# A change to a kernel

A Trainium2 kernel in raw Bass. Each change is traced through the code before it is run; then its result is given, and at the end why.

## The inputs

From the reference program:

~~~python
kernel_name = 'mk_adj_resnorm_d1_adj_r2_44ead8'
_drawn_inputs = setup_inputs
def setup_inputs(seed: int=0):
    np.random.seed(seed)
    _w = jnp.asarray
    def _rec_inputs():
        import jax
        import jax.numpy as jnp
        _gk = jax.random.key(seed)
        x = -1.394e-06 + 0.9999 * jax.random.normal(jax.random.fold_in(_gk, 1), (4096, 256), jnp.float32)
        _a = jax.random.bernoulli(jax.random.fold_in(_gk, 2), 0.000976562, (4096, 4096))
        _a = jnp.logical_or(_a, jnp.swapaxes(_a, -1, -2))
        _a = jnp.logical_or(_a, jnp.eye(4096, dtype=bool))
        adj = _a
        return (x, adj)
    x, adj = _rec_inputs()
    def _L0_gnn_setup():
        import jax, jax.numpy as jnp
        import numpy as np
        import math
        N = 4096
        D_IN = 256
        LOCAL_D = 256
        GLOBAL_D = 256
        key = jax.random.key(seed)
        ks = jax.random.split(key, 16)
        s = 1.0 / math.sqrt(D_IN)
        adj = jax.random.bernoulli(ks[0], 0.01, (N, N))
        adj = adj | jnp.eye(N, dtype=bool)
        return {'adj_matrix': adj, 'x': jax.random.normal(ks[1], (N, D_IN), jnp.float32), 'masked_x': jax.random.normal(ks[2], (N, D_IN), jnp.float32), 'Wlq': jax.random.normal(ks[3], (D_IN, LOCAL_D), jnp.float32) * s, 'Wlk': jax.random.normal(ks[4], (D_IN, LOCAL_D), jnp.float32) * s, 'Wlv': jax.random.normal(ks[5], (D_IN, D_IN), jnp.float32) * s, 'blv': jax.random.normal(ks[6], (D_IN,), jnp.float32) * 0.01, 'Wgq': jax.random.normal(ks[7], (D_IN, GLOBAL_D), jnp.float32) * s, 'Wgk': jax.random.normal(ks[8], (D_IN, GLOBAL_D), jnp.float32) * s, 'Wgv': jax.random.normal(ks[9], (D_IN, D_IN), jnp.float32) * s, 'bgv': jax.random.normal(ks[10], (D_IN,), jnp.float32) * 0.01, 'Wes': jax.random.normal(ks[11], (D_IN, 1), jnp.float32) * s, 'Wev': jax.random.normal(ks[12], (D_IN, D_IN), jnp.float32) * s, 'bev': jax.random.normal(ks[13], (D_IN,), jnp.float32) * 0.01}
    _L0_gnn_all = _L0_gnn_setup()
    _L0_gnn_in = {k: v for k, v in _L0_gnn_all.items() if k in ('masked_x', 'Wlq', 'Wlk', 'Wlv', 'blv', 'Wgq', 'Wgk', 'Wgv', 'bgv', 'Wes', 'Wev', 'bev')}
    del _L0_gnn_all
    return {'x': x, 'adj': adj, 'L0_gnn_masked_x': _L0_gnn_in['masked_x'], 'L0_gnn_Wlq': _L0_gnn_in['Wlq'], 'L0_gnn_Wlk': _L0_gnn_in['Wlk'], 'L0_gnn_Wlv': _L0_gnn_in['Wlv'], 'L0_gnn_blv': _L0_gnn_in['blv'], 'L0_gnn_Wgq': _L0_gnn_in['Wgq'], 'L0_gnn_Wgk': _L0_gnn_in['Wgk'], 'L0_gnn_Wgv': _L0_gnn_in['Wgv'], 'L0_gnn_bgv': _L0_gnn_in['bgv'], 'L0_gnn_Wes': _L0_gnn_in['Wes'], 'L0_gnn_Wev': _L0_gnn_in['Wev'], 'L0_gnn_bev': _L0_gnn_in['bev']}
def setup_inputs(seed=0):
    import zlib
    import numpy as np
    out = dict(_drawn_inputs(seed))
    spreads = {}
    factors = {'L0_gnn_blv': 8.0,
     'L0_gnn_Wgq': 8.0,
     'L0_gnn_Wgk': 8.0,
     'L0_gnn_Wgv': 50.544,
     'L0_gnn_bgv': 64.0,
     'L0_gnn_bev': 64.0}
    for name, (base, spread) in spreads.items():
        noise = np.random.default_rng([zlib.crc32(name.encode()), seed]).standard_normal(out[name].shape)
        drawn = base * np.exp(spread * noise) if base else spread * noise
        out[name] = jnp.asarray(drawn.astype(out[name].dtype))
    for name, factor in factors.items():
        out[name] = (out[name] * factor).astype(out[name].dtype)
    return out
~~~

## The kernel

This version passes the check below. Parts that the changes do not touch are left out, as marked.

~~~python
import concourse.bass as bass
from concourse import mybir
from concourse.alu_op_type import AluOpType as ALU
from contextlib import ExitStack
FP32 = mybir.dt.float32
F32R = mybir.dt.float32r
U8 = mybir.dt.uint8
ACT = mybir.ActivationFunctionType
AX = mybir.AxisListType.X
P = 128
N = 4096
D = 256
DC = D // P
KT = N // P
QB = 256
NB = N // QB
QT = QB // P
GK = 4
GW = GK * QB
GB = KT // GK
RING = 11
NG = NB * GB
VW = D + 2
EW = D + 2
ES = 2
EO = D + 4
OW = D + 1
LAG_EXP = 9
LAG_PV = 10
LW = 512
NL = N // LW
SCALE = 1.0 / 16.0
MASKED = -1e9
SQ = 32
NQ = P // SQ
EPS = 1e-5
def held_apart(eng, count, passed):
    if not isinstance(count, int):
        eng.sem_inc(passed, 1)
def build(nc, x, xT, mxT, mx, mask, w, out):
    ctx = ExitStack()
    with ctx:
        def sb(name, shape, dt, to=ctx):
            return to.enter_context(nc.sbuf_tensor(name, shape, dt))
        def pb(name, shape, to=ctx):
            return to.enter_context(nc.psum_tensor(name, shape, FP32))
        def sem(name):
            return ctx.enter_context(nc.semaphore(name))
        q_dram = nc.dram_tensor("queries", (NB, P, DC, QB), FP32, kind="Internal").ap()
        e_dram = nc.dram_tensor("self_values", (NB, P, QT, EO), FP32, kind="Internal").ap()
        rows_dram = nc.dram_tensor("biased_rows", (2, P, QT, D), FP32, kind="Internal").ap()
# ... lines 52 to 72 left out
def prologue(nc, sb, pb, sem, xT, mxT, w, mask, q_dram, e_dram, k_hi, k_lo, v_hi, v_lo, g_val, blv, one, consts,
             q_raw, q_in, mask_in, q_loaded, q_hi_done, q_split, mask_loaded):
    WARM = 3
    XS = 4
    AHEAD = 2
    own = ExitStack()
    with own:
        stage = sb("stage", [P, XS, DC, LW], FP32, own)
# ... lines 81 to 103 left out
        m_ps = pb("m_ps", [P, DC, D], own)
        g_ps = pb("g_ps", [P, 512], own)
        e_ps = pb("e_ps", [P, 2, 512], own)
        wlv_in, blv_in = sem("wlv_in"), sem("blv_in")
        lqk_in, global_in, self_in = sem("lqk_in"), sem("global_in"), sem("self_in")
        LB = LW // QB
        x_staged = [sem(f"x_staged_{n}") for n in range(XS)]
        first_staged = [sem(f"first_staged_half_{n}") for n in range(4)]
        bias_moved, second_low = sem("bias_moved"), sem("second_low")
        first_high, second_high, third_low = sem("first_high"), sem("second_high"), sem("third_low")
        m_staged = [sem("m_staged_even"), sem("m_staged_odd")]
        tidy = sem("tidy")
        wlv_split, wev_split = sem("wlv_split"), sem("wev_split")
        mm_made, mm_hi_done, mm_split = sem("mm_made"), sem("mm_hi_done"), sem("mm_split")
        key_hi, first_low, key_lo = sem("key_hi"), sem("first_low"), sem("key_lo")
# ... lines 119 to 128 left out
        LT = LW // P
        HL = NL // 2
        def pieces(eng, body):
            body(0, 0)
            body(1, 1)
            with eng.Fori(1, HL) as u:
                body(2 * u, 0)
                body(2 * u + 1, 1)
        def place(k):
            return 2 * (k % 2) + k // 2
        def made_values(i, k):
            return v_ps[:, i % 3, place(k)] if i % 3 < 2 else e_ps[:, k % 2, D * (k // 2):D * (k // 2 + 1)]
        def in_places(i):
            if i % 3 == 2:
                return e_ps[:].rearrange("p m (n d) -> p n m d", d=D)
            return v_ps[:, i % 3].rearrange("p (m n) d -> p n m d", m=2)
        def in_pairs(a):
            return a.rearrange("p (n m) d -> p n m d", m=2)
        def inner(i):
            return not isinstance(i, int) or i >= 0
        def prologue_sync(sp):
# ... lines 150 to 152 left out
            def wide(name):
                return w[name].rearrange("(a n) -> a n", a=1).broadcast_to([P, D])
            def square(name):
                return w[name].rearrange(rows, p=P)
            for n in range(4):
                half = slice(QB * (n % 2), QB * (n % 2 + 1))
                sp.dma_start(stage[:, n // 2, :, half], xs[:, n // 2, :, half]).then_inc(first_staged[n], 16)
            weights = {3: [(wlq[:], square("WlqT"), lqk_in), (wlk[:], square("WlkT"), lqk_in)],
                       4: [(wgk[:], square("Wgk"), global_in), (wgq[:], square("WgqT"), global_in)],
                       5: [(wgv[:], square("Wgv"), global_in), (wev[:, :, ES:EW], square("Wev"), self_in)],
                       6: [(wev[:, 0, 0:1], w["Wes"][0:P, :], self_in), (wev[:, 1, 0:1], w["Wes"][P:D, :], self_in)],
                       7: [(bgv[:], wide("bgv"), global_in), (bev[:, ES:EW], wide("bev"), self_in), (blv[:], wide("blv"), blv_in)]}
            for i in range(2, NL):
                if i == XS:
                    sp.wait_ge(first_low, 2)
                    sp.wait_ge(v_made, 1)
                if i == XS + 1:
# ... lines 170 to 172 left out
                if i > XS + 1:
                    sp.wait_ge(key_lo, i - XS - 1)
                sp.dma_start(stage[:, i % XS], xs[:, i]).then_inc(x_staged[i % XS], 16)
                for to, array, done in weights.get(i, []):
                    sp.dma_start(to, array).then_inc(done, 16)
            def load_m(i, h):
                if inner(i - 2):
                    sp.wait_ge(m_lo_done, i - 1)
                    held_apart(sp, i, sp_aside)
                else:
                    sp.wait_ge(key_lo, NL - XS + h - 1)
                sp.dma_start(stage[:, h], ms[:, bass.ds(i, 1)].squeeze(1)).then_inc(m_staged[h], 16)
            def store(i):
                for n in range(2):
                    sp.wait_ge(q_taken, DC * i + n + 1)
                    held_apart(sp, i, sp_aside)
                    sp.dma_start(q_dram[bass.ds(LB * i, LB), :, n].rearrange("b p n -> p b n"),
                                 q_out[:, n].rearrange("p (b n) -> p b n", n=QB)).then_inc(q_stored[n], 16)
                    sp.wait_ge(e_done, LT * i + QT * (n + 1))
                    held_apart(sp, i, sp_aside)
                    sp.dma_start(e_dram[bass.ds(LB * i + n, 1)].squeeze(0), e_out[:, QT * n:QT * (n + 1)]).then_inc(e_stored[n], 16)
# ... lines 194 to 205 left out
                store(i)
        def prologue_scalar(act):
            rows = "(c p) n -> p c n"
            act.dma_start(wlv[:], w["Wlv"].rearrange(rows, p=P)).then_inc(wlv_in, 16)
            def keys_high(i):
                act.wait_ge(x_staged[i % XS], 16 * (i // XS + (i % XS > 1)))
                for c in range(DC):
                    nc.scalar.activation(k_hi[:, c, LW * i:LW * (i + 1)], stage[:, i % XS, c], ACT.Copy,
                                         accum_out=x_sum[:, c, i:i + 1]).then_inc(key_hi, 1)
            def values_high(i):
                act.wait_ge(v_made, i + 1)
                nc.scalar.activation(in_pairs(v_hi[:, LT * i:LT * (i + 1), 0:D]), in_places(i), ACT.Copy).then_inc(v_hi_done, 1)
            def half_high(i, n, done):
                act.wait_ge(first_staged[2 * i + n], 16)
                for c in range(DC):
                    nc.scalar.activation(k_hi[:, c, LW * i + QB * n:LW * i + QB * (n + 1)], stage[:, i, c, QB * n:QB * (n + 1)], ACT.Copy,
                                         accum_out=x_sum[:, c, i + NL * n:i + NL * n + 1]).then_inc(done, 1)
            act.wait_ge(wlv_in, 16)
            nc.scalar.activation(wlv_hi[:], wlv[:], ACT.Copy).then_inc(wlv_split, 1)
            half_high(0, 1, first_high)
            half_high(1, 0, second_high)
# ... lines 227 to 231 left out
            act.wait_ge(mm_made, 1)
            nc.scalar.activation(mm_hi[:], m_ps[:], ACT.Copy, scale=SCALE).then_inc(mm_hi_done, 1)
            for i in range(NL - AHEAD, NL - 1):
                values_high(i)
            def rows_high(i, h):
                act.wait_ge(m_staged[h], 8 * (i - h) + 16)
                if inner(i - 2):
                    act.wait_ge(e_made, LT * (i - 1))
                nc.scalar.activation(m_hi[h][:], stage[:, h], ACT.Copy).then_inc(m_hi_done, 1)
            def take_queries(i, c, before=True):
                act.wait_ge(q_made, DC * i + c + 1)
                if before:
                    act.wait_ge(q_stored[c], 16 * i)
                nc.scalar.activation(q_out[:, c], q_ps[:, c], ACT.Copy).then_inc(q_taken, 1)
            rows_high(0, 0)
            act.wait_ge(g_score_in, 1)
            act.wait_ge(self_in, 64)
            nc.scalar.activation(wev_hi[:], wev[:], ACT.Copy).then_inc(wev_split, 1)
            values_high(NL - 1)
            act.wait_ge(g_val_made, 1)
# ... lines 252 to 263 left out
            act.wait_ge(q_loaded, 16)
            nc.scalar.activation(q_in[:, 0, 0], q_raw[:], ACT.Copy).then_inc(q_hi_done, 1)
            for c in range(DC):
                take_queries(NL - 1, c)
        def prologue_gpsimd(pool):
            nc.gpsimd.memset(one[:], 1.0).then_inc(tidy, 1)
            nc.gpsimd.memset(consts[:], -0.5).then_inc(tidy, 1)
            nc.gpsimd.memset(bev[:, 0:ES], 0.0).then_inc(tidy, 1)
            nc.gpsimd.memset(e_out[:, :, EW:EO], 1.0).then_inc(tidy, 1)
            nc.gpsimd.memset(g_val[:, D:OW], 1.0).then_inc(tidy, 1)
        def prologue_vector(dve):
            nc.vector.memset(zeros[:], 0.0).then_inc(zeros_made, 1)
            dve.wait_ge(tidy, 5)
            nc.vector.tensor_copy(v_hi[:, :, D:VW], one[:, 0:2].unsqueeze(1).broadcast_to([P, KT, 2])).then_inc(tidy, 1)
            dve.wait_ge(wlv_in, 16)
            dve.wait_ge(wlv_split, 1)
            nc.vector.tensor_tensor(wlv_lo[:], wlv[:], wlv_hi[:], ALU.subtract).then_inc(wlv_split, 1)
            def half_low(i, n, high, count, done):
                half = slice(QB * n, QB * (n + 1))
                at = slice(LW * i + QB * n, LW * i + QB * (n + 1))
                dve.wait_ge(high, count)
                nc.vector.tensor_tensor(k_lo[:, :, at], stage[:, i, :, half], k_hi[:, :, at], ALU.subtract).then_inc(done, 1)
            half_low(0, 1, first_high, DC, first_low)
            half_low(1, 0, second_high, DC, second_low)
            half_low(0, 0, first_high, 2 * DC, first_low)
            half_low(1, 1, second_high, 2 * DC, second_low)
            def keys_low(i):
                at = slice(LW * i, LW * (i + 1))
                if i == 2:
                    for c, done in ((0, third_low), (1, key_lo)):
                        dve.wait_ge(key_hi, DC * (i - 2) + c + 1)
                        nc.vector.tensor_tensor(k_lo[:, c, at], stage[:, i, c], k_hi[:, c, at], ALU.subtract).then_inc(done, 1)
                    return
                dve.wait_ge(key_hi, DC * (i - 1))
                nc.vector.tensor_tensor(k_lo[:, :, at], stage[:, i % XS], k_hi[:, :, at], ALU.subtract).then_inc(key_lo, 1)
            def values_low(i):
                dve.wait_ge(v_hi_done, i + 1)
                at = slice(LT * i, LT * (i + 1))
                nc.vector.tensor_tensor(in_pairs(v_lo[:, at]), in_places(i), in_pairs(v_hi[:, at, 0:D]), ALU.subtract).then_inc(v_lo_done, 1)
            def rows_low(i, h):
                dve.wait_ge(m_hi_done, i + 1)
                if inner(i - 2):
                    dve.wait_ge(e_made, LT * (i - 1))
                nc.vector.tensor_tensor(m_lo[h][:], stage[:, h], m_hi[h][:], ALU.subtract).then_inc(m_lo_done, 1)
            for i in range(2, NL - 1):
                keys_low(i)
# ... lines 310 to 340 left out
            def self_bias(i, before=True):
                for t in range(LT):
                    dve.wait_ge(e_made, LT * i + t + 1)
                    if before and t % QT == 0:
                        dve.wait_ge(e_stored[t // QT], 16 * i)
                    nc.vector.tensor_tensor(e_out[:, t, 0:EW], e_ps[:, t % 2, 0:EW], bev[:], ALU.add).then_inc(e_done, 1)
# ... lines 347 to 358 left out
        def prologue_tensor(pe):
            def product(out, hi, lo, rhs_hi, rhs_lo):
                steps = [(c, a, b) for c in range(DC) for a, b in ((hi, rhs_hi), (hi, rhs_lo), (lo, rhs_hi))]
                for n, (c, a, b) in enumerate(steps):
                    last = nc.tensor.matmul(out, a(c), b(c), start=(n == 0), stop=(n == len(steps) - 1))
                return last
            def first_values():
                pe.wait_ge(first_staged[0], 16)
                pe.wait_ge(wlv_in, 16)
                for k in range(LT // 2):
                    for c in range(DC):
                        nc.tensor.matmul(made_values(0, k), stage[:, 0, c, P * k:P * (k + 1)], wlv[:, c],
                                         start=(c == 0), stop=(c == DC - 1))
                passes = [(k_hi, wlv_hi, wlv_split, 1), (k_hi, wlv_lo, wlv_split, 2), (k_lo, wlv_hi, first_low, 1)]
                pe.wait_ge(first_high, DC)
                for n, (keys, weights, done, count) in enumerate(passes):
                    pe.wait_ge(done, count)
                    for k in range(LT // 2, LT):
                        at = slice(k * P, (k + 1) * P)
                        for c in range(DC):
                            last = nc.tensor.matmul(made_values(0, k), keys[:, c, at], weights[:, c],
                                                    start=(n == 0 and c == 0), stop=(n == 2 and c == DC - 1))
                last.then_inc(v_made, 1)
            def values(i, tiles):
# ... lines 383 to 387 left out
                    if i > 2:
                        pe.wait_ge(v_lo_done, i - 2)
                for k in tiles:
                    if i == 1 and k % (LT // 2) == 0:
                        pe.wait_ge(second_low, 2 * k // LT + 1)
                    at = slice((LT * i + k) * P, (LT * i + k + 1) * P)
                    last = product(made_values(i, k), lambda c: k_hi[:, c, at], lambda c: k_lo[:, c, at],
# ... lines 395 to 431 left out
            def queries(i, h, j):
                if j == 0:
                    pe.wait_ge(m_hi_done, i + 1)
                    pe.wait_ge(m_lo_done, i + 1)
                if inner(i - 1):
                    pe.wait_ge(q_taken, DC * (i - 1) + j + 1)
                at = slice(P * j, P * (j + 1))
                product(q_ps[:, j], lambda c: mm_hi[:, c, at], lambda c: mm_lo[:, c, at],
                        lambda c: m_hi[h][:, c], lambda c: m_lo[h][:, c]).then_inc(q_made, 1)
            def self_values(i, h, t):
                at = slice(P * t, P * (t + 1))
                if inner(i - 1) or t >= 2:
                    pe.wait_ge(e_done, LT * i + t - 1)
                product(e_ps[:, t % 2, 0:EW], lambda c: m_hi[h][:, c, at], lambda c: m_lo[h][:, c, at],
                        lambda c: wev_hi[:, c], lambda c: wev_lo[:, c]).then_inc(e_made, 1)
            def body(i, h):
                for j in range(DC):
                    queries(i, h, j)
                    if inner(i - 1):
                        for t in range(2 * j, 2 * j + 2):
                            self_values(i, h, t)
                if not inner(i - 1):
                    pe.wait_ge(wev_split, 2)
                    for t in range(LT):
                        self_values(i, h, t)
# ... lines 457 to 461 left out
def attention(nc, sb, pb, sem, x, mx, mask, out, q_dram, e_dram, rows_dram, k_hi, k_lo, v_hi, v_lo, g_val, blv, one, consts,
              q_raw, q_in, end_rows_in, mask_in, q_loaded, q_hi_done, q_split, mask_loaded, first, last_stores, m_lo_done, q_taken, e_done):
    with ExitStack() as early:
        ring = sb("ring", [P, RING, GW], FP32, early)
    p_lo = sb("p_lo", [P, RING, GW], F32R)
    p_hi = sb("p_hi", [P, 2, GW], F32R)
    top = sb("top", [P, GW], FP32)
# ... lines 469 to 492 left out
    scores_ready, pv_done = sem("scores_ready"), sem("pv_done")
    slot_filled, masked, shifted = sem("slot_filled"), sem("masked"), sem("shifted")
    top_steps, max_found, max_spread = sem("top_steps"), sem("max_found"), sem("max_spread")
    top_turned, quads_made, quads_moved, peak_moved = sem("top_turned"), sem("quads_made"), sem("quads_moved"), sem("peak_moved")
    exp_done, hi_ready = sem("exp_done"), sem("hi_ready")
# ... lines 498 to 507 left out
    ahead_loaded, ahead_biased, ahead_stored = sem("ahead_loaded"), sem("ahead_biased"), sem("ahead_stored")
    end_steps, end_rstd_made, end_rows, end_stored = sem("end_steps"), sem("end_rstd_made"), sem("end_rows"), sem("end_stored")
    FREE_EARLY = 4
    TOPS = GB + 2
    STAT = 2 * QT
    LB = NB - 1
    HALVED = (0, GB * LB)
    HW = GW // 2
    halves = [slice(0, HW), slice(HW, GW)]
    END_HIGH = 7
    END_SELF = (NG - LAG_PV - 1) % RING
    def first_of(t, n):
        return (t - n) // GB if t >= n and (t - n) % GB == 0 and (t - n) // GB < NB else None
    x_end, mx_end = end_rows_in[:, 0], end_rows_in[:, 1]
    e_end = ring[:, END_SELF, 0:QT * EO].rearrange("p (t d) -> p t d", d=EO)
    sum_end = top[:, 0:QT * OW].rearrange("p (t d) -> p t d", d=OW)
    def high(g):
        return p_hi[:, g % 2] if g < NG - 2 else p_lo[:, (g - END_HIGH) % RING]
    def own_values(e):
        return e_in if e < LB else e_end
    def sums(e, t):
        return o_ps[:, t] if e < LB else s_ps[:, 0, 512 * t:512 * (t + 1)]
    rows = "(b t p) d -> b p t d"
    x_rows, mx_rows, out_rows = (a.rearrange(rows, t=QT, p=P) for a in (x, mx, out))
    block = nc.Block()
    with block:
        @block.sync
        def _(sp):
            first["sync"](sp)
            def mask_group(g):
                if g < NG:
                    b, j = divmod(g, GB)
                    sp.wait_ge(masked, g - 1)
                    sp.dma_start(mask_in[:, g % 2], mask[b, j // 2][:, GW * (j % 2):GW * (j % 2 + 1)]).then_inc(mask_loaded[g % 2], 16)
            def rows_in(e):
                if e > 0:
                    sp.wait_ge(merged, QT * e)
                sp.dma_start(mx_in[:], mx_rows[e] if e < LB - 1 else rows_dram[0]).then_inc(mx_loaded, 16)
            def x_in(e):
                if e > 0:
                    sp.wait_ge(y_stored, 16 * e)
                sp.dma_start(y_rows[:], x_rows[e] if e < LB - 1 else rows_dram[1]).then_inc(x_loaded, 16)
            def end_in():
                sp.wait_ge(pv_done, NG - LAG_PV)
                sp.dma_start(e_end, e_dram[LB]).then_inc(end_self_loaded, 16)
            def end_rows_loads():
                sp.wait_ge(scores_ready, GB * LB)
                sp.dma_start(x_end, x_rows[LB]).then_inc(end_loaded, 16)
                sp.dma_start(mx_end, mx_rows[LB]).then_inc(end_loaded, 16)
            for b in range(NB + 2):
# ... lines 558 to 581 left out
                    sp.dma_start(e_in[:], e_dram[b - 1]).then_inc(e_loaded, 16)
                mask_group(GB * b + 5)
                if b == 1:
                    sp.wait_ge(ahead_biased, 2)
                    sp.dma_start(rows_dram[0], mx_in[:]).then_inc(ahead_stored, 16)
                    sp.dma_start(rows_dram[1], y_rows[:]).then_inc(ahead_stored, 16)
                    mask_group(GB * b + 6)
                    sp.wait_ge(ahead_stored, 32)
                if 0 <= b - 1 < LB:
                    rows_in(b - 1)
                for j in range(7 if b == 1 else 6, GB + 2):
                    mask_group(GB * b + j)
            for t in range(QT):
                sp.wait_ge(end_rows, t + 1)
# ... lines 596 to 653 left out
            def weigh_all(p):
                if p in HALVED:
                    weigh(p, 0, GK // 2)
                    weigh(p, GK // 2, GK).then_inc(pv_done, 1)
                else:
                    weigh(p, 0, GK).then_inc(pv_done, 1)
# ... lines 660 to 673 left out
        def _(dve):
            first["vector"](dve)
            def mask_scores(g):
                j = g % GB
                dve.wait_ge(scores_ready, g + 1)
                dve.wait_ge(slot_filled, g + 1)
                dve.wait_ge(mask_loaded[g % 2], 16 * (g // 2 + 1))
                nc.vector.copy_predicated(ring[:, g % RING], mask_in[:, g % 2],
                                          s_ps[:, j % 2]).then_inc(masked, 1)
            def running_max(g):
                c, i = divmod(g, GB)
                dve.wait_ge(masked, g + 1)
                if g == 1:
                    for done, count in last_stores:
                        dve.wait_ge(done, count)
                if i == 1:
                    nc.vector.tensor_tensor(top[:], ring[:, (g - 1) % RING], ring[:, g % RING], ALU.max).then_inc(top_steps, 1)
                else:
                    dve.wait_ge(top_steps, TOPS * c + i - 1)
                    nc.vector.tensor_tensor(top[:], top[:], ring[:, g % RING], ALU.max).then_inc(top_steps, 1)
            def fold_early(c):
                dve.wait_ge(top_steps, TOPS * c + GB - 2)
                nc.vector.tensor_tensor(top[:, 0:2 * QB], top[:, 0:2 * QB], top[:, 2 * QB:4 * QB],
                                        ALU.max).then_inc(top_steps, 1)
            def fold_max(c):
                g = GB * (c + 1) - 1
                dve.wait_ge(masked, g + 1)
                for n in range(2):
                    dve.wait_ge(top_steps, TOPS * c + GB - 1 + n)
                    nc.vector.tensor_tensor(top[:, 0:2 * QB], top[:, 0:2 * QB], ring[:, g % RING, halves[n]],
                                            ALU.max).then_inc(top_steps, 1)
                dve.wait_ge(top_steps, TOPS * c + GB + 1)
                nc.vector.tensor_tensor(top[:, 0:QB], top[:, 0:QB], top[:, QB:2 * QB], ALU.max).then_inc(top_steps, 1)
            def find_max(c):
                dve.wait_ge(top_steps, TOPS * (c + 1))
                nc.vector.transpose(top[:, QB:2 * QB], top[:, 0:QB]).then_inc(top_turned, 1)
                dve.wait_ge(top_turned, c + 1)
                nc.vector.tensor_reduce(quads[:, 0], top[:, QB:2 * QB].rearrange("p (b k) -> p b k", k=SQ),
                                        AX, ALU.max).then_inc(quads_made, 1)
                dve.wait_ge(quads_made, c + 1)
                for a in range(1, NQ):
                    nc.vector.tensor_reduce(quads[0:SQ, a], quads[SQ * a:SQ * (a + 1), 0].unsqueeze(2), AX, ALU.max).then_inc(quads_moved, 1)
                dve.wait_ge(quads_moved, (NQ - 1) * (c + 1))
                nc.vector.tensor_reduce(peak[0:SQ], quads[0:SQ].rearrange("p a b -> p b a"), AX, ALU.max).then_inc(max_found, 1)
                dve.wait_ge(max_found, c + 1)
                for a in range(1, NQ):
                    nc.vector.tensor_reduce(peak[SQ * a:SQ * (a + 1)], peak[0:SQ].unsqueeze(2), AX, ALU.max).then_inc(peak_moved, 1)
            def spread_max(c):
                dve.wait_ge(peak_moved, (NQ - 1) * (c + 1))
                if c > 1:
                    dve.wait_ge(shifted, GB * (c - 1))
                nc.vector.transpose(spread[:, QB * (c % 2):QB * (c % 2 + 1)].rearrange("p (b k) -> p b k", k=SQ),
                                    peak[:].unsqueeze(2).broadcast_to([P, QB // SQ, SQ])).then_inc(max_spread, 1)
            def shift_columns(g, at, done):
                s = ring[:, g % RING, at].rearrange("p (k q) -> p k q", q=QB)
                m = spread[:, QB * (g // GB % 2):QB * (g // GB % 2 + 1)].unsqueeze(1).broadcast_to([P, (at.stop - at.start) // QB, QB])
                nc.vector.tensor_tensor(s, s, m, ALU.subtract).then_inc(done, 1)
            def shift_scores(g):
                c, i = divmod(g, GB)
                if i == 0:
                    dve.wait_ge(max_spread, c + 1)
                if g in HALVED:
                    shift_columns(g, halves[0], half_shifted)
                    shift_columns(g, halves[1], shifted)
                else:
                    shift_columns(g, slice(0, GW), shifted)
            def low_columns(g, at, done):
                nc.vector.tensor_tensor(p_lo[:, g % RING, at], ring[:, g % RING, at], high(g)[:, at],
                                        ALU.subtract).then_inc(done, 1)
            def low_parts(g):
                if g in HALVED:
                    dve.wait_ge(half_hi_ready, HALVED.index(g) + 1)
                    dve.wait_ge(half_exp_done, HALVED.index(g) + 1)
                    low_columns(g, halves[0], half_lo_ready)
                    dve.wait_ge(hi_ready, g + 1)
                    dve.wait_ge(exp_done, g + 1)
                    low_columns(g, halves[1], lo_ready[g % 2])
                else:
                    dve.wait_ge(hi_ready, g + 1)
                    dve.wait_ge(exp_done, g + 1)
                    low_columns(g, slice(0, GW), lo_ready[g % 2])
# ... lines 755 to 768 left out
            def base(e, tiles=range(QT)):
                for t in tiles:
                    dve.wait_ge(self_made, QT * e + t + 1)
                    own = own_values(e)[:, t, ES:ES + OW]
                    nc.vector.scalar_tensor_tensor(own, g_val[:], part_w[:, e % 2, t, 2:3], own,
                                                   ALU.mult, ALU.add).then_inc(base_made, 1)
            def add_part(c):
                dve.wait_ge(part_taken, QT * (c + 1))
                dve.wait_ge(base_made, QT * (c + 1))
                nc.vector.tensor_tensor(total[:], total[:], e_in[:, :, ES:ES + OW], ALU.add).then_inc(part_added, 1)
            def add_bias(e):
                dve.wait_ge(part_added, e + 1)
                for t in range(QT):
                    nc.vector.scalar_tensor_tensor(total[:, t, 0:D], blv[:], total[:, t, D:OW], total[:, t, 0:D],
                                                   ALU.mult, ALU.add).then_inc(bias_added, 1)
            def bias_rows(to, op):
                dve.wait_ge(end_loaded, 32)
                nc.vector.tensor_tensor(to, to, blv[:].unsqueeze(1).broadcast_to([P, QT, D]), op).then_inc(biased, 1)
            def bias_ahead():
                dve.wait_ge(ahead_loaded, 32)
                wide = blv[:].unsqueeze(1).broadcast_to([P, QT, D])
                nc.vector.tensor_tensor(mx_in[:], mx_in[:], wide, ALU.subtract).then_inc(ahead_biased, 1)
                nc.vector.tensor_tensor(y_rows[:], y_rows[:], wide, ALU.add).then_inc(ahead_biased, 1)
            def merge(e):
                dve.wait_ge(part_added, e + 1)
                nc.vector.reciprocal(rden[:], total[:, :, D]).then_inc(rden_made, 1)
                if e < LB - 1:
                    dve.wait_ge(bias_added, QT * (e + 1))
                dve.wait_ge(rden_made, e + 1)
                dve.wait_ge(mx_loaded, 16 * (e + 1))
                for t in range(QT):
                    nc.vector.scalar_tensor_tensor(total[:, t, 0:D], total[:, t, 0:D], rden[:, t:t + 1], mx_in[:, t],
                                                   ALU.mult, ALU.max).then_inc(merged, 1)
            def add_rows(e):
                dve.wait_ge(merged, QT * (e + 1))
                dve.wait_ge(x_loaded, 16 * (e + 1))
                nc.vector.tensor_tensor(total[:, :, 0:D], total[:, :, 0:D], y_rows[:], ALU.add).then_inc(y_ready, 1)
            def moments(e):
                dve.wait_ge(y_ready, e + 1)
                for t in range(QT):
                    nc.vector.bn_stats(stats[:, t], total[:, t, 0:D]).then_inc(stat_steps, 1)
                dve.wait_ge(stat_steps, STAT * e + QT)
                if e > 0:
                    dve.wait_ge(rstd_steps, 2 * e)
                for t in range(QT):
                    nc.vector.bn_aggr(mean_var[:, t], stats[:, t]).then_inc(stat_steps, 1)
            def norm_shift(e):
                dve.wait_ge(stat_steps, STAT * (e + 1))
                dve.wait_ge(rstd_steps, 2 * (e + 1))
                if e > 0:
                    dve.wait_ge(normed, QT * e)
                nc.vector.scalar_tensor_tensor(shift[:], mean_var[:, :, 0], -1.0, rstd[:], ALU.mult, ALU.mult).then_inc(shift_ready, 1)
            def finish_sums(t):
# ... lines 822 to 831 left out
                nc.vector.scalar_tensor_tensor(y, y, end_rden[:, t:t + 1], mx_end[:, t],
                                               ALU.mult, ALU.max).then_inc(end_steps, 1)
                dve.wait_ge(end_steps, n + 3)
                nc.vector.tensor_tensor(y, y, x_end[:, t], ALU.add).then_inc(end_steps, 1)
# ... lines 836 to 841 left out
            def finish_rows():
                for t in range(QT):
                    dve.wait_ge(end_rstd_made, t + 1)
                    nc.vector.tensor_scalar(x_end[:, t], sum_end[:, t, 0:D], end_moments[:, t, 0:1], end_rstd[:, t:t + 1],
                                            ALU.subtract, ALU.mult).then_inc(end_rows, 1)
            for t in range(NG):
                i = t % GB
                if GB <= t < LAG_PV + 2:
                    continue
                if i == GB - 1 and t > 2 * GB:
                    shift_scores(t - GB)
                if i == GB - 1:
                    fold_early(t // GB)
                mask_scores(t)
                if i == GB - 1:
                    fold_max(t // GB)
                    if t == GB - 1:
                        mask_scores(GB)
                    find_max(t // GB)
                if LAG_PV + 2 <= t < 2 * GB - 1:
                    shift_scores(t - GB + 1)
# ... lines 863 to 882 left out
                    low_parts(t - LAG_EXP)
                if 0 < i < GB - 1:
                    running_max(t)
                if t == GB + 4:
                    bias_ahead()
                if (e := first_of(t, GB + 9)) is not None:
                    base(e)
# ... lines 890 to 932 left out
        def _(act):
            first["scalar"](act)
            def queries_high(b):
                act.wait_ge(q_loaded, 16 * (b + 1))
                if b > 1:
                    act.wait_ge(scores_ready, GB * (b - 1))
                nc.scalar.activation(q_in[:, b % 2, 0], q_raw[:], ACT.Copy).then_inc(q_hi_done, 1)
            def halved_exponentials(g):
                n = HALVED.index(g)
                s, hi = ring[:, g % RING], p_hi[:, g % 2]
                act.wait_ge(half_shifted, n + 1)
                if g > 1:
                    act.wait_ge(pv_done, g - 1)
                nc.scalar.activation(hi[:, halves[0]], s[:, halves[0]], ACT.Exp).then_inc(half_hi_ready, 1)
                nc.scalar.activation(s[:, halves[0]], s[:, halves[0]], ACT.Exp).then_inc(half_exp_done, 1)
                act.wait_ge(shifted, g + 1)
                nc.scalar.activation(hi[:, halves[1]], s[:, halves[1]], ACT.Exp).then_inc(hi_ready, 1)
                nc.scalar.activation(s[:, halves[1]], s[:, halves[1]], ACT.Exp).then_inc(exp_done, 1)
            def part_weights(e):
                act.wait_ge(negmax_made, e + 1)
                if e > 1:
                    act.wait_ge(base_made, QT * (e - 1))
                    act.wait_ge(part_taken, QT * (e - 1))
                for t in range(QT):
                    nc.scalar.activation(part_w[:, e % 2, t], tops[:, e % 2, t], ACT.Exp,
                                         bias=neg_max[:, t:t + 1]).then_inc(part_w_ready, 1)
            def self_part(e):
                act.wait_ge(part_w_ready, QT * (e + 1))
                for t in range(QT):
                    own = own_values(e)[:, t, ES:ES + OW]
                    nc.scalar.activation(own, own, ACT.Copy, scale=part_w[:, e % 2, t, 1:2]).then_inc(self_made, 1)
            def exponentials(g):
                act.wait_ge(shifted, g + 1)
                if g > 1:
                    act.wait_ge(pv_done, g - 1 if g < NG - 2 else g - END_HIGH + 1)
                nc.scalar.activation(high(g), ring[:, g % RING], ACT.Exp).then_inc(hi_ready, 1)
                nc.scalar.activation(ring[:, g % RING], ring[:, g % RING], ACT.Exp).then_inc(exp_done, 1)
                if g == GB * LB + 4:
                    part_weights(LB)
                if g == GB * LB + 5:
                    self_part(LB)
            def take_part(c):
                act.wait_ge(pv_done, GB * (c + 1))
                act.wait_ge(part_w_ready, QT * (c + 1))
                if c > 0:
                    act.wait_ge(normed, QT * c)
                for t in range(QT):
                    nc.scalar.activation(total[:, t], o_ps[:, t, 0:OW], ACT.Copy,
                                         scale=part_w[:, c % 2, t, 0:1]).then_inc(part_taken, 1)
            def normalise(e):
                act.wait_ge(shift_ready, e + 1)
                for t in range(QT):
                    nc.scalar.activation(y_rows[:, t], total[:, t, 0:D], ACT.Identity, bias=shift[:, t:t + 1],
                                         scale=rstd[:, t:t + 1]).then_inc(normed, 1)
# ... lines 987 to 1007 left out
        def _(pool):
            first["gpsimd"](pool)
            def fill(slot):
                nc.gpsimd.memset(ring[:, slot], MASKED).then_inc(slot_filled, 1)
            def queries_low(b):
                pool.wait_ge(q_hi_done, b + 1)
                nc.gpsimd.tensor_tensor(q_in[:, b % 2, 1], q_raw[:], q_in[:, b % 2, 0], ALU.subtract).then_inc(q_split, 1)
            def low_parts(g):
                pool.wait_ge(hi_ready, g + 1)
                pool.wait_ge(exp_done, g + 1)
                nc.gpsimd.tensor_tensor(p_lo[:, g % RING], ring[:, g % RING], p_hi[:, g % 2], ALU.subtract).then_inc(lo_ready[g % 2], 1)
            def refill(g):
                if g + RING < NG:
                    pool.wait_ge(pv_done, g + 1)
                    fill(g % RING)
            def inverse_std(e):
                pool.wait_ge(stat_steps, STAT * (e + 1))
                if e > 0:
                    pool.wait_ge(normed, QT * e)
                nc.gpsimd.tensor_scalar(var_eps[:], mean_var[:, :, 1], EPS, 1.0, ALU.add, ALU.mult).then_inc(rstd_steps, 1)
                pool.wait_ge(rstd_steps, 2 * e + 1)
                nc.gpsimd.tensor_tensor(rstd[:], var_eps[:], consts[:, 0:2], ALU.pow).then_inc(rstd_steps, 1)
            pool.wait_ge(m_lo_done, NL)
            for slot in range(FREE_EARLY):
                fill(slot)
            pool.wait_ge(e_done, NL * LW // P)
            for done, count in last_stores:
                pool.wait_ge(done, count)
            for slot in range(FREE_EARLY, RING):
                fill(slot)
# ... lines 1038 to 1046 left out
            for g in range(GB * LB + 2, GB * LB + 6, 2):
                pool.wait_ge(lo_ready[0], g // 2)
                low_parts(g)
            inverse_std(LB - 1)
# ... lines 1051 to 1053 left out
def kernel(**inputs):
# ... lines 1055 to 1059 left out
    def given(name, a):
        a = np.ascontiguousarray(a)
        arrays["in_" + name] = a
        return nc.dram_tensor("in_" + name, a.shape, mybir.dt.from_np(a.dtype), kind="ExternalInput").ap()
# ... lines 1064 to 1073 left out
    out = nc.dram_tensor("result", (N, D), FP32, kind="ExternalOutput").ap()
# ... lines 1075 to 1078 left out
~~~

## The check

Each version is built for the chip and then run in the instruction-level simulator with its race detector on. The run must end, and the outputs must be finite and agree with the reference within bounds. A version can fail by a data race, a semaphore race, a deadlock, NaN or inf, wrong values, a read of memory that it has not written, or a refusal by the build. The simulator fills memory that was never written with NaN and refuses most reads of bytes that still belong to an earlier tile.

## Change 1, to the kernel above

~~~diff
--- before.py
+++ after.py
@@ -156,7 +156,11 @@
                 return w[name].rearrange(rows, p=P)
             for n in range(4):
                 half = slice(QB * (n % 2), QB * (n % 2 + 1))
-                sp.dma_start(stage[:, n // 2, :, half], xs[:, n // 2, :, half]).then_inc(first_staged[n], 16)
+                if n == 0:
+                    for c in range(DC):
+                        sp.dma_start(stage[:, 0, c, half], xs[:, 0, c, half]).then_inc(first_staged[0], 16)
+                else:
+                    sp.dma_start(stage[:, n // 2, :, half], xs[:, n // 2, :, half]).then_inc(first_staged[n], 16)
             weights = {3: [(wlq[:], square("WlqT"), lqk_in), (wlk[:], square("WlkT"), lqk_in)],
                        4: [(wgk[:], square("Wgk"), global_in), (wgq[:], square("WgqT"), global_in)],
                        5: [(wgv[:], square("Wgv"), global_in), (wev[:, :, ES:EW], square("Wev"), self_in)],
@@ -206,7 +210,8 @@
                 store(i)
         def prologue_scalar(act):
             rows = "(c p) n -> p c n"
-            act.dma_start(wlv[:], w["Wlv"].rearrange(rows, p=P)).then_inc(wlv_in, 16)
+            for c in range(DC):
+                act.dma_start(wlv[:, c], w["Wlv"].rearrange(rows, p=P)[:, c]).then_inc(wlv_in, 16)
             def keys_high(i):
                 act.wait_ge(x_staged[i % XS], 16 * (i // XS + (i % XS > 1)))
                 for c in range(DC):
@@ -216,11 +221,11 @@
                 act.wait_ge(v_made, i + 1)
                 nc.scalar.activation(in_pairs(v_hi[:, LT * i:LT * (i + 1), 0:D]), in_places(i), ACT.Copy).then_inc(v_hi_done, 1)
             def half_high(i, n, done):
-                act.wait_ge(first_staged[2 * i + n], 16)
+                act.wait_ge(first_staged[2 * i + n], 16 if 2 * i + n else 16 * DC)
                 for c in range(DC):
                     nc.scalar.activation(k_hi[:, c, LW * i + QB * n:LW * i + QB * (n + 1)], stage[:, i, c, QB * n:QB * (n + 1)], ACT.Copy,
                                          accum_out=x_sum[:, c, i + NL * n:i + NL * n + 1]).then_inc(done, 1)
-            act.wait_ge(wlv_in, 16)
+            act.wait_ge(wlv_in, 16 * DC)
             nc.scalar.activation(wlv_hi[:], wlv[:], ACT.Copy).then_inc(wlv_split, 1)
             half_high(0, 1, first_high)
             half_high(1, 0, second_high)
@@ -275,7 +280,7 @@
             nc.vector.memset(zeros[:], 0.0).then_inc(zeros_made, 1)
             dve.wait_ge(tidy, 5)
             nc.vector.tensor_copy(v_hi[:, :, D:VW], one[:, 0:2].unsqueeze(1).broadcast_to([P, KT, 2])).then_inc(tidy, 1)
-            dve.wait_ge(wlv_in, 16)
+            dve.wait_ge(wlv_in, 16 * DC)
             dve.wait_ge(wlv_split, 1)
             nc.vector.tensor_tensor(wlv_lo[:], wlv[:], wlv_hi[:], ALU.subtract).then_inc(wlv_split, 1)
             def half_low(i, n, high, count, done):
@@ -363,10 +368,10 @@
                     last = nc.tensor.matmul(out, a(c), b(c), start=(n == 0), stop=(n == len(steps) - 1))
                 return last
             def first_values():
-                pe.wait_ge(first_staged[0], 16)
-                pe.wait_ge(wlv_in, 16)
-                for k in range(LT // 2):
-                    for c in range(DC):
+                for c in range(DC):
+                    pe.wait_ge(first_staged[0], 16 * (c + 1))
+                    pe.wait_ge(wlv_in, 16 * (c + 1))
+                    for k in range(LT // 2):
                         nc.tensor.matmul(made_values(0, k), stage[:, 0, c, P * k:P * (k + 1)], wlv[:, c],
                                          start=(c == 0), stop=(c == DC - 1))
                 passes = [(k_hi, wlv_hi, wlv_split, 1), (k_hi, wlv_lo, wlv_split, 2), (k_lo, wlv_hi, first_low, 1)]
@@ -508,10 +513,10 @@
     ahead_loaded, ahead_biased, ahead_stored = sem("ahead_loaded"), sem("ahead_biased"), sem("ahead_stored")
     end_steps, end_rstd_made, end_rows, end_stored = sem("end_steps"), sem("end_rstd_made"), sem("end_rows"), sem("end_stored")
     FREE_EARLY = 4
-    TOPS = GB + 2
     STAT = 2 * QT
     LB = NB - 1
     HALVED = (0, GB * LB)
+    HIGH_FIRST = (1, GB * LB + 1)
     HW = GW // 2
     halves = [slice(0, HW), slice(HW, GW)]
     END_HIGH = 7
@@ -521,6 +526,8 @@
     x_end, mx_end = end_rows_in[:, 0], end_rows_in[:, 1]
     e_end = ring[:, END_SELF, 0:QT * EO].rearrange("p (t d) -> p t d", d=EO)
     sum_end = top[:, 0:QT * OW].rearrange("p (t d) -> p t d", d=OW)
+    def first_top(c):
+        return (GB + 1) * c + (c > 0)
     def high(g):
         return p_hi[:, g % 2] if g < NG - 2 else p_lo[:, (g - END_HIGH) % RING]
     def own_values(e):
@@ -582,14 +589,16 @@
                     sp.dma_start(e_in[:], e_dram[b - 1]).then_inc(e_loaded, 16)
                 mask_group(GB * b + 5)
                 if b == 1:
+                    mask_group(GB * b + 6)
+                    mask_group(GB * b + 7)
                     sp.wait_ge(ahead_biased, 2)
                     sp.dma_start(rows_dram[0], mx_in[:]).then_inc(ahead_stored, 16)
                     sp.dma_start(rows_dram[1], y_rows[:]).then_inc(ahead_stored, 16)
-                    mask_group(GB * b + 6)
+                    mask_group(GB * b + 8)
                     sp.wait_ge(ahead_stored, 32)
                 if 0 <= b - 1 < LB:
                     rows_in(b - 1)
-                for j in range(7 if b == 1 else 6, GB + 2):
+                for j in range(9 if b == 1 else 6, GB + 2):
                     mask_group(GB * b + j)
             for t in range(QT):
                 sp.wait_ge(end_rows, t + 1)
@@ -689,23 +698,28 @@
                 if i == 1:
                     nc.vector.tensor_tensor(top[:], ring[:, (g - 1) % RING], ring[:, g % RING], ALU.max).then_inc(top_steps, 1)
                 else:
-                    dve.wait_ge(top_steps, TOPS * c + i - 1)
+                    dve.wait_ge(top_steps, first_top(c) + i - 1)
                     nc.vector.tensor_tensor(top[:], top[:], ring[:, g % RING], ALU.max).then_inc(top_steps, 1)
             def fold_early(c):
-                dve.wait_ge(top_steps, TOPS * c + GB - 2)
+                dve.wait_ge(top_steps, first_top(c) + GB - 2)
                 nc.vector.tensor_tensor(top[:, 0:2 * QB], top[:, 0:2 * QB], top[:, 2 * QB:4 * QB],
                                         ALU.max).then_inc(top_steps, 1)
-            def fold_max(c):
+            def fold_last(c):
                 g = GB * (c + 1) - 1
                 dve.wait_ge(masked, g + 1)
                 for n in range(2):
-                    dve.wait_ge(top_steps, TOPS * c + GB - 1 + n)
+                    dve.wait_ge(top_steps, first_top(c) + GB - 1 + n)
                     nc.vector.tensor_tensor(top[:, 0:2 * QB], top[:, 0:2 * QB], ring[:, g % RING, halves[n]],
                                             ALU.max).then_inc(top_steps, 1)
-                dve.wait_ge(top_steps, TOPS * c + GB + 1)
+            def fold_max(c):
+                dve.wait_ge(top_steps, first_top(c) + GB - 1)
+                nc.vector.tensor_tensor(top[:, 0:2 * QB], top[:, 0:2 * QB], top[:, 2 * QB:4 * QB],
+                                        ALU.max).then_inc(top_steps, 1)
+            def fold_rest(c):
+                dve.wait_ge(top_steps, first_top(c + 1) - 1)
                 nc.vector.tensor_tensor(top[:, 0:QB], top[:, 0:QB], top[:, QB:2 * QB], ALU.max).then_inc(top_steps, 1)
             def find_max(c):
-                dve.wait_ge(top_steps, TOPS * (c + 1))
+                dve.wait_ge(top_steps, first_top(c + 1))
                 nc.vector.transpose(top[:, QB:2 * QB], top[:, 0:QB]).then_inc(top_turned, 1)
                 dve.wait_ge(top_turned, c + 1)
                 nc.vector.tensor_reduce(quads[:, 0], top[:, QB:2 * QB].rearrange("p (b k) -> p b k", k=SQ),
@@ -850,13 +864,18 @@
                     continue
                 if i == GB - 1 and t > 2 * GB:
                     shift_scores(t - GB)
+                if t == GB - 1:
+                    fold_early(0)
+                mask_scores(t)
+                if t == GB - 1:
+                    fold_last(0)
+                    fold_rest(0)
+                    mask_scores(GB)
+                elif i == GB - 1:
+                    running_max(t)
+                    fold_max(t // GB)
+                    fold_rest(t // GB)
                 if i == GB - 1:
-                    fold_early(t // GB)
-                mask_scores(t)
-                if i == GB - 1:
-                    fold_max(t // GB)
-                    if t == GB - 1:
-                        mask_scores(GB)
                     find_max(t // GB)
                 if LAG_PV + 2 <= t < 2 * GB - 1:
                     shift_scores(t - GB + 1)
@@ -883,7 +902,7 @@
                     low_parts(t - LAG_EXP)
                 if 0 < i < GB - 1:
                     running_max(t)
-                if t == GB + 4:
+                if t == GB + 6:
                     bias_ahead()
                 if (e := first_of(t, GB + 9)) is not None:
                     base(e)
@@ -963,14 +982,21 @@
                     nc.scalar.activation(own, own, ACT.Copy, scale=part_w[:, e % 2, t, 1:2]).then_inc(self_made, 1)
             def exponentials(g):
                 act.wait_ge(shifted, g + 1)
-                if g > 1:
-                    act.wait_ge(pv_done, g - 1 if g < NG - 2 else g - END_HIGH + 1)
-                nc.scalar.activation(high(g), ring[:, g % RING], ACT.Exp).then_inc(hi_ready, 1)
+                if g in HIGH_FIRST:
+                    if g > 1:
+                        act.wait_ge(pv_done, g - 1)
+                    nc.scalar.activation(high(g), ring[:, g % RING], ACT.Exp).then_inc(hi_ready, 1)
+                    nc.scalar.activation(ring[:, g % RING], ring[:, g % RING], ACT.Exp).then_inc(exp_done, 1)
+                    return
                 nc.scalar.activation(ring[:, g % RING], ring[:, g % RING], ACT.Exp).then_inc(exp_done, 1)
                 if g == GB * LB + 4:
                     part_weights(LB)
                 if g == GB * LB + 5:
                     self_part(LB)
+                act.wait_ge(exp_done, g + 1)
+                if g > 1:
+                    act.wait_ge(pv_done, g - 1 if g < NG - 2 else g - END_HIGH + 1)
+                nc.scalar.activation(high(g), ring[:, g % RING], ACT.Copy).then_inc(hi_ready, 1)
             def take_part(c):
                 act.wait_ge(pv_done, GB * (c + 1))
                 act.wait_ge(part_w_ready, QT * (c + 1))
@@ -1014,7 +1040,6 @@
                 nc.gpsimd.tensor_tensor(q_in[:, b % 2, 1], q_raw[:], q_in[:, b % 2, 0], ALU.subtract).then_inc(q_split, 1)
             def low_parts(g):
                 pool.wait_ge(hi_ready, g + 1)
-                pool.wait_ge(exp_done, g + 1)
                 nc.gpsimd.tensor_tensor(p_lo[:, g % RING], ring[:, g % RING], p_hi[:, g % 2], ALU.subtract).then_inc(lo_ready[g % 2], 1)
             def refill(g):
                 if g + RING < NG:
~~~

### Trace

1. The hunks, in order.
 - `prologue_sync`: the `n == 0` load becomes two DMAs, one per `c`, into `stage[:, 0, c, 0:256]`, both incrementing `first_staged[0]`.
 - `prologue_scalar`: the `wlv` load becomes two DMAs, both on `wlv_in`; waits become 32 in `half_high(0, 0)` and before `wlv_hi`.
 - `prologue_vector`: the `wlv_in` wait becomes 32.
 - `first_values`: `c` becomes the outer loop, with waits at 16 and 32 on both semaphores; PSUM `v_ps` group 0.
 - Constants: `TOPS` goes; `HIGH_FIRST = (1, 121)` and `first_top` arrive.
 - Sync: mask groups 14, 15 move ahead of the `ahead_biased` wait, 16 ahead of `ahead_stored`.
 - Maximum fold: split into `fold_last`, `fold_max`, `fold_rest`; `top`, `top_steps`.
 - DVE loop: the order at `i == 7`; `bias_ahead` moves from t = 12 to t = 14.
 - `exponentials`: the exponential in place first, then a Copy into `high(g)`; `hi_ready`, `exp_done`.
 - Pool `low_parts`: loses the `exp_done` wait.

2. Split loads, counts. DC = 2. SP issues `dma_start(stage[:, 0, 0, half], ...)` and then `dma_start(stage[:, 0, 1, half], ...)`, each `.then_inc(first_staged[0], 16)`, with no wait between. ACT issues two `wlv` loads in the same manner on `wlv_in`. Final values are 32 and 32. The consumers `half_high(0, 0)` with 2 * 0 + 0 = 0 wait for `16 * DC` = 32, and `wlv_hi` and `wlv_lo` wait for 32. Those are full totals and sound.

3. `first_values`, first trip. At c = 0, PE runs `wait_ge(first_staged[0], 16)` and `wait_ge(wlv_in, 16)`, then reads `stage[:, 0, 0, ...]` and `wlv[:, 0]`. Question: does 16 identify the c = 0 load? Both DMAs are in flight together on one semaphore. The Trainium skill's page on DMA says that each transfer's sixteen counts come from engines finishing independently, that completion is not FIFO per issuing queue, and that with two in flight on one semaphore a wait for the first multiple can pass on counts contributed by the second. Here, eight increments of the first DMA plus eight of the second reach 16, or the second DMA alone does. Nothing else orders the c = 0 bytes before the matmul; the order in which SP or ACT issued the loads is not completion order.
 So the value 16 can be met by different increments, on `first_staged[0]` and again on `wlv_in`. At c = 1 the wait for 32 is sound, but the c = 0 matmuls have already been issued.

4. Does another wait rescue it? Before `pe.wait_ge(first_staged[0], 16 * (c + 1))` in the printed `first_values` nothing waits on `wlv_split` or `first_high`; those come in the later passes. The surrounding kernel gives `mask_loaded` two semaphores by parity, and `mask_group(g)` waits for `masked` at g - 1 before reuse, so only one load per semaphore is in flight. `lqk_in` and `global_in` are shared, but their consumers are partly left out; the printed wait on shared `self_in` is at 64, its full total. No rescue is printed, so the suspicion stands.

5. PSUM in `first_values`. `place(0)` = 0 and `place(1)` = 2. The view `"p (m n) d"` with m = 2 puts places 0, 1 in one 2 KiB bank and 2, 3 in the other. The two groups now open together, k = 0 and k = 1, lie in different banks, so the start of k = 1 does not clear the bits of k = 0. Groups k = 2, 3 start after both have ended. This closes.

6. Maximum counts. GB = 8. `first_top(0)` = 0, `first_top(1)` = 10, `first_top(2)` = 19. For c = 0: running steps i = 1..6 give 6, `fold_early` waits 6 and makes 7, `fold_last` waits 7 and 8 and makes 9, `fold_rest` waits 9 and makes 10, `find_max` waits 10. For c = 1: steps i = 1..7 give 17, `fold_max` waits 10 + 7 = 17 and makes 18, `fold_rest` waits 18 and makes 19. At i = 7 `running_max` waits first_top + 6, the step before it. For c = 15, the start is 136 and the end 145; the arithmetic is consistent. Both halves of the last group are covered by the full-width step. Any remaining use of `TOPS` would sit in left-out lines.

7. Mask order. `mask_group(14)` waits `masked` 13 and `mask_group(15)` waits 14, and neither needs `bias_ahead`. DVE at t = 14 masks (count 15) and then runs `bias_ahead`, which releases SP; `mask_group(16)` waits 15, already reached. The list then resumes at j = 9, group 17, after `rows_in(0)`, so no group is skipped or doubled. No cycle appears in the printed lines.

8. `exponentials`. For g = 2: `exp_done` reaches 3 after the in-place Exp, ACT waits for 3, then waits `pv_done` 1 and copies into `p_hi[:, 0]`. The `exp_done` wait covers the same-engine read after write. `hi_ready` therefore implies `exp_done` for such groups, which covers the removed Pool wait. Printed Pool calls take g = 122 and 124, outside `HIGH_FIRST`; the other Pool calls are left out. DVE `low_parts` keeps both waits for g = 1 and 121.

9. Late groups. At g = 124 and 125, `part_weights(15)` and `self_part(15)` now precede the Copy. `end_in` needs `pv_done` 118, which rests on groups up to 117, already released by ACT. The producer of `negmax_made` is in `row_max`, left out, so a hang there can be neither shown nor excluded.

10. Weighing. The fold counts, mask order and PSUM banks close; the late ACT order is partly unseen. The certain fault is in the prologue, met first: PE waits for 16 on semaphores that two unordered DMAs raise to 32. Stale reads are its consequence on some schedules, but the ambiguous wait is present on all of them. The forecast is a semaphore race at `first_staged[0]` or `wlv_in` in `first_values`.

Verdict before the run: it fails with a semaphore race (chance of passing: 6 in 100).

### Result

The version failed with a semaphore race.

~~~text
SemaphoreRace: PE (I-641) waits for semaphore $114 first_staged_half_0 >= 16, which can be met by SP (I-52) (incremented it to 16) and also by SP (I-53) (incremented it to 32): on hardware the wait may pass after either.
~~~

## Trying a fix

Steps 3 and 4 found this fault. SP's two loads, I-52 and I-53, take `first_staged[0]` to 16 and 32, and PE's I-641 waits for 16. `wlv_in` has the same slip on ACT's queue. Each `c` needs its own semaphore, with both required where both halves are read.

~~~diff
--- before.py
+++ after.py
@@ -110,4 +110,6 @@
         x_staged = [sem(f"x_staged_{n}") for n in range(XS)]
         first_staged = [sem(f"first_staged_half_{n}") for n in range(4)]
+        first_parts = [first_staged[0], sem("first_staged_second_part")]
+        wlv_parts = [wlv_in, sem("wlv_in_second_part")]
         bias_moved, second_low = sem("bias_moved"), sem("second_low")
         first_high, second_high, third_low = sem("first_high"), sem("second_high"), sem("third_low")
@@ -159,5 +161,5 @@
                 if n == 0:
                     for c in range(DC):
-                        sp.dma_start(stage[:, 0, c, half], xs[:, 0, c, half]).then_inc(first_staged[0], 16)
+                        sp.dma_start(stage[:, 0, c, half], xs[:, 0, c, half]).then_inc(first_parts[c], 16)
                 else:
                     sp.dma_start(stage[:, n // 2, :, half], xs[:, n // 2, :, half]).then_inc(first_staged[n], 16)
@@ -212,5 +214,5 @@
             rows = "(c p) n -> p c n"
             for c in range(DC):
-                act.dma_start(wlv[:, c], w["Wlv"].rearrange(rows, p=P)[:, c]).then_inc(wlv_in, 16)
+                act.dma_start(wlv[:, c], w["Wlv"].rearrange(rows, p=P)[:, c]).then_inc(wlv_parts[c], 16)
             def keys_high(i):
                 act.wait_ge(x_staged[i % XS], 16 * (i // XS + (i % XS > 1)))
@@ -222,9 +224,12 @@
                 nc.scalar.activation(in_pairs(v_hi[:, LT * i:LT * (i + 1), 0:D]), in_places(i), ACT.Copy).then_inc(v_hi_done, 1)
             def half_high(i, n, done):
-                act.wait_ge(first_staged[2 * i + n], 16 if 2 * i + n else 16 * DC)
+                act.wait_ge(first_staged[2 * i + n], 16)
+                if 2 * i + n == 0:
+                    act.wait_ge(first_parts[1], 16)
                 for c in range(DC):
                     nc.scalar.activation(k_hi[:, c, LW * i + QB * n:LW * i + QB * (n + 1)], stage[:, i, c, QB * n:QB * (n + 1)], ACT.Copy,
                                          accum_out=x_sum[:, c, i + NL * n:i + NL * n + 1]).then_inc(done, 1)
-            act.wait_ge(wlv_in, 16 * DC)
+            for part in wlv_parts:
+                act.wait_ge(part, 16)
             nc.scalar.activation(wlv_hi[:], wlv[:], ACT.Copy).then_inc(wlv_split, 1)
             half_high(0, 1, first_high)
@@ -281,5 +286,6 @@
             dve.wait_ge(tidy, 5)
             nc.vector.tensor_copy(v_hi[:, :, D:VW], one[:, 0:2].unsqueeze(1).broadcast_to([P, KT, 2])).then_inc(tidy, 1)
-            dve.wait_ge(wlv_in, 16 * DC)
+            for part in wlv_parts:
+                dve.wait_ge(part, 16)
             dve.wait_ge(wlv_split, 1)
             nc.vector.tensor_tensor(wlv_lo[:], wlv[:], wlv_hi[:], ALU.subtract).then_inc(wlv_split, 1)
@@ -370,6 +376,6 @@
             def first_values():
                 for c in range(DC):
-                    pe.wait_ge(first_staged[0], 16 * (c + 1))
-                    pe.wait_ge(wlv_in, 16 * (c + 1))
+                    pe.wait_ge(first_parts[c], 16)
+                    pe.wait_ge(wlv_parts[c], 16)
                     for k in range(LT // 2):
                         nc.tensor.matmul(made_values(0, k), stage[:, 0, c, P * k:P * (k + 1)], wlv[:, c],
~~~

Each of the four semaphores now receives one DMA and ends at 16, so no wait can be met by the other load, and PE can still start on `c` = 0 alone. Readers of both parts wait for both. The new risks are two more semaphores and a left-out wait for 32 on an old one. The larger one is a fault hidden behind the first, in the late ACT order or the moved `bias_ahead`; steps 5 to 8 found none in the printed lines. Chance of passing: 80 in 100.

The patched version passed the check.

The run confirms the fault's cure: each part of the load has its own semaphore, and PE can still begin with `c` = 0. The patched version was not run on a chip. No part of the change is given up, though ACT waits for both parts before its first `c` in `half_high(0, 0)`, more order than that read needs.

## Why change 1 failed

The rule that decides the case is in the checker's message and in the Trainium skill's page on DMA: the engines of a transfer finish independently, so with two transfers in flight on one semaphore a count of 16 may be filled partly by the second. The first matmuls could then read bytes that have not landed, so the result could be wrong on a chip too (not run). Before the change each of these two semaphores had one DMA, and 16 was its full total.

The trace in hindsight. Step 3 decided it. The run with the message names `first_staged[0]` alone; the same form on `wlv_in` follows from the code and was mended in the same patch, so no run tested it by itself.

The numbers recount: GB = 32 / 4 = 8, NB = 16, LB = 15, first tops 0, 10, 19, 136, 145. In step 6, "Both halves of the last group are covered by the full-width step" holds for the later chunks, which use `running_max`; chunk 0 covers its last group by `fold_last` over `halves[n]`.

Steps 6, 8 and 9 leaned on left-out lines: uses of `TOPS`, other Pool calls, the producer of `negmax_made`. The patched version keeps the later fold, mask and exponential code of the change and passes, so no fault that the check finds was hidden there.

To carry over. When one DMA is split into several that can be in flight together on the same semaphore, check that every wait is for the full total, or that each piece has its own semaphore; a wait for a partial multiple does not say which piece landed. A wait for a partial multiple is sound where the later piece's increments are ordered after the wait, or after the increments that it counts.
